# A change to a kernel

A Trainium2 kernel in raw Bass. Each change is traced through the code before it is run; then its result is given, and at the end why.

## The inputs

The reference program's inputs, by name, type and shape:

~~~text
x: float32 [16, 128, 128]
ctx_1024: float32 [16, 128, 128]
g_xattn: float32 [4]
g_ffn: float32 [4]
L0_xattn_W_proj: float32 [128, 128]
L0_xattn_b_proj: float32 [128]
L0_ffn_Wg: float32 [128, 8]
L0_ffn_W1: float32 [8, 128, 256]
L0_ffn_W2: float32 [8, 128, 256]
L0_ffn_W3: float32 [8, 256, 128]
L1_xattn_gamma_x: float32 [128]
L1_xattn_beta_x: float32 [128]
L1_xattn_gamma_l: float32 [128]
L1_xattn_beta_l: float32 [128]
L1_xattn_Wq: float32 [128, 512]
L1_xattn_Wkv: float32 [128, 1024]
L1_xattn_Wo: float32 [512, 128]
L1_ffn_router_w: float32 [16, 128]
L1_ffn_router_bias: float32 [16]
L1_ffn_up_proj: float32 [16, 128, 64]
L1_ffn_gate_proj: float32 [16, 128, 64]
L1_ffn_down_proj: float32 [16, 64, 128]
L1_ffn_sh_gate: float32 [128, 128]
L1_ffn_sh_up: float32 [128, 128]
L1_ffn_sh_down: float32 [128, 128]
L2_xattn_W_q: float32 [128, 128]
L2_xattn_b_q: float32 [128]
L2_xattn_W_k: float32 [128, 128]
L2_xattn_b_k: float32 [128]
L2_xattn_W_v: float32 [128, 128]
L2_xattn_b_v: float32 [128]
L2_xattn_W_out: float32 [128, 128]
L2_xattn_b_out: float32 [128]
L2_ffn_W_r: float32 [128, 128]
L2_ffn_W_k: float32 [128, 128]
L2_ffn_W_v: float32 [128, 128]
L2_ffn_mu_r: float32 [128]
L2_ffn_mu_k: float32 [128]
L3_xattn_Wq: float32 [128, 128]
L3_xattn_bq: float32 [128]
L3_xattn_Wk: float32 [128, 128]
L3_xattn_bk: float32 [128]
L3_xattn_Wv: float32 [128, 128]
L3_xattn_bv: float32 [128]
L3_xattn_Wo: float32 [128, 128]
L3_xattn_bo: float32 [128]
L3_ffn_Wr: float32 [8, 128]
L3_ffn_W1: float32 [8, 512, 128]
L3_ffn_b1: float32 [8, 512]
L3_ffn_W2: float32 [8, 128, 512]
L3_ffn_b2: float32 [8, 128]
~~~

## The kernel

This version passes the check below. Parts that the changes do not touch are left out, as marked.

~~~python
import concourse.bass as bass
from concourse import mybir
from contextlib import ExitStack
import numpy as np
FP32 = mybir.dt.float32
BF16 = mybir.dt.bfloat16
FP32R = mybir.dt.float32r
U32 = mybir.dt.uint32
I32 = mybir.dt.int32
ALU = mybir.AluOpType
ACT = mybir.ActivationFunctionType
AX = mybir.AxisListType
B, T, D = 16, 128, 128
EPS = 1e-5
# ... lines 15 to 26 left out
SHARE = B * T
REGIONS = (E0 + 1, E1 + 1)
LINE = D + 4
RING = 8
LINES = 6
# ... lines 32 to 47 left out
def views(tile, parts):
    at, out = 0, {}
# ... lines 50 to 58 left out
def at(tile, b):
    if isinstance(b, int):
        return tile[:, b, :]
    return tile[:, bass.ds(b, 1), :].rearrange("p o n -> p (o n)")
def wait(eng, sem, value):
    if not isinstance(value, int) or value > 0:
        eng.wait_ge(sem, value)
def wait_apart(eng, k, sem, value):
    wait(eng, sem, value)
    if not isinstance(value, int):
        eng.sem_inc(k.passed, 1)
def walk(eng, stages):
    lags = [lag for _, lag in stages]
    for t in range(min(lags), max(lags) + B):
        for stage, lag in stages:
            if 0 <= t - lag < B:
                stage(t - lag, (t - lag) % 2)
def keep_warm(nc, k, bank, columns, times=1):
    for _ in range(times):
        nc.tensor.matmul(k.bank[:, bank, 0:columns], k.c["ident"], k.consts_t[:, 0:columns], start=True, stop=True)
# ... lines 79 to 82 left out
    s.raw_stats, s.stats, s.var_eps, s.rstd = sems.new(prefix, "raw_stats stats var_eps rstd")
    return s
class Sublayer:
    def __init__(self, nc, core):
        self.nc, self.core, self.held, self.following, self.cleared = nc, core, [], [], False
    def new(self, prefix, text, following=False):
        made = [self.nc.alloc_semaphore(f"{prefix}_{name}") for name in text.split()]
        if following:
            self.following += made
        else:
            self.held += made
        return made
# ... lines 95 to 109 left out
def set_up(nc, ctx, k, a):
    def sb(name, shape, dt=FP32):
        return ctx.enter_context(nc.sbuf_tensor(name, shape, dt))
# ... lines 113 to 155 left out
    k.half = sb("half_and_eps", [128, 2])
    k.logits = sb("logits", [128, B, E1])
    k.shares = sb("expert_shares", [128, 2, B])
# ... lines 159 to 162 left out
    k.small = sb("small", [128, 256])
# ... lines 164 to 186 left out
def layer_norm_steps(nc, k, sem, st, mv, rstd, twice=False):
    def statistics(dve, src, s, n, used):
# ... lines 189 to 191 left out
        nc.vector.bn_aggr(mv[:, s, :], st[:, s, :]).then_inc(sem.stats, 1)
    def deviation(pool, s, n):
        wait(pool, sem.stats, n)
        if twice:
            nc.gpsimd.tensor_scalar(rstd[:, s, 0:1], mv[:, s, 1:2], 1.0 + EPS, EPS * EPS, ALU.mult,
                                    ALU.add).then_inc(sem.var_eps, 1)
        else:
            nc.gpsimd.tensor_tensor(rstd[:, s, 0:1], mv[:, s, 1:2], k.half[:, 1:2], ALU.add).then_inc(sem.var_eps, 1)
        wait(pool, sem.var_eps, n)
        nc.gpsimd.tensor_tensor(rstd[:, s, 1:2], rstd[:, s, 0:1], k.half[:, 0:1], ALU.pow).then_inc(sem.rstd, 1)
    def normalise(dve, dst, src, s, n):
        wait(dve, sem.rstd, n)
        return nc.vector.tensor_scalar(dst, src, mv[:, s, 0:1], rstd[:, s, 1:2], ALU.subtract, ALU.mult)
    return statistics, deviation, normalise
def routing_steps(nc, k, s, ld, n, layer):
    def choose(dve, b):
        wait(dve, s.logits_out, b + 1)
        nc.vector.max(k.top8[:, b, :], k.logits[:, b, 0:n]).then_inc(s.top, 1)
        wait(dve, s.top, b + 1)
        nc.vector.max_index(k.topi[:, b, :], k.top8[:, b, :], k.logits[:, b, 0:n]).then_inc(s.top_index, 1)
# ... lines 212 to 216 left out
    def place(dve, b, ranks):
        wait(dve, s.ranked, b + 1)
        wait(dve, s.slots, b)
        nc.vector.tensor_tensor(k.prod[:, :, 0:n], k.pick[:, b % 2, :, 0:n], over(ranks, 2, 1),
                                ALU.mult).then_inc(s.picked, 1)
        wait(dve, s.picked, b + 1)
        with nc.allow_low_precision(reason="one term of each sum is not zero, a whole number under 2**24"):
            nc.vector.tensor_reduce(k.slots[:, b, :], k.prod[:, :, 0:n], AX.X, ALU.add).then_inc(s.slots, 1)
    def rank(pe, b, ranks):
        wait(pe, s.pick, b + 1)
        wait(pe, s.marked, 2)
        wait(pe, s.counted, b)
        wait(pe, s.picked, b)
        nc.tensor.matmul(ranks, k.ones[:, 0, :], k.hist[:, 0, 0:n], start=True, stop=False)
        nc.tensor.matmul(ranks, k.ones[:, 0, :], k.hist[:, 1, 0:n], start=False, stop=False)
        nc.tensor.matmul(ranks, k.ones[:, 1, :], k.pick[:, b % 2, 0, 0:n], start=False, stop=False)
        nc.tensor.matmul(ranks, k.ones[:, 1, :], k.pick[:, b % 2, 1, 0:n], start=False, stop=True).then_inc(s.ranked, 1)
    def begin(pool):
        nc.gpsimd.iota(k.hist[:, 0, 0:n], [[SHARE // T, n]], base=0, channel_multiplier=0,
                       allow_small_or_imprecise_dtypes=True).then_inc(s.marked, 1)
        nc.gpsimd.memset(k.hist[:, 1, 0:n], 0.0).then_inc(s.marked, 1)
        if layer == 2:
            nc.gpsimd.iota(k.marks[:, :, :], [[2 * T, B], [1, 2]], base=TAGS, channel_multiplier=2,
                           allow_small_or_imprecise_dtypes=True).then_inc(s.marked, 1)
        pool.wait_ge(s.marked, 3 if layer == 2 else 2)
    def count(pool, b):
        wait(pool, s.ranked, b + 1)
        nc.gpsimd.tensor_tensor(k.hist[:, :, 0:n], k.hist[:, :, 0:n], k.pick[:, b % 2, :, 0:n],
                                ALU.add).then_inc(s.counted, 1)
    def mark(pool, b):
        wait(pool, ld.sent[b % LINES], lines_sent(layer, b))
# ... lines 248 to 256 stand in the diff
    return choose, place, rank, begin, count, mark, send
ROUTING = "top top_index pick picked slots ranked counted marked tagged"
def routing_names(sems, prefix, s):
    (s.top, s.top_index, s.pick, s.picked, s.slots, s.ranked, s.counted, s.marked, s.tagged) = sems.new(prefix, ROUTING)
def line_free(dve, s, ld, layer, b):
    wait(dve, s.xT2, b + 1 - LINES)
    wait(dve, ld.sent[b % LINES], lines_sent(layer, b))
def blocks_stored(layers, slot):
    return 16 * sum((2 * SHARE // T + n - 1 - slot + RING - 1) // RING for n in (E0, E1)[:layers])
def late_steps(nc, k, s, ld, layer):
    def fetch(pool, b):
        if b == 0:
            for slot in range(RING):
                pool.wait_ge(ld.stored[slot], blocks_stored(layer + 1, slot))
        wait(pool, s.late, b - 1)
        for j in range(2):
            nc.gpsimd.indirect_dma_start(k.late[:, b % 2, j, :], None, k.regions[layer],
                                         bass.IndirectOffsetOnAxis(k.slots[:, b, j:j + 1], 0)).then_inc(ld.late[b % 2], 16)
    def add_late(dve, b):
        wait(dve, ld.late[b % 2], 32 * (B // 2 * layer + b // 2 + 1))
        for j in range(2):
            wait(dve, s.half, b + 1) if j else None
            nc.vector.scalar_tensor_tensor(k.x[:, b, :], k.late[:, b % 2, j, 0:D], k.shares[:, j, b:b + 1], k.x[:, b, :],
                                           ALU.mult, ALU.add).then_inc(s.late if j else s.half, 1)
        wait(dve, s.late, b + 1)
    return fetch, add_late
def lines_sent(layer, b):
    return 32 * ((B - b % LINES + LINES - 1) // LINES * layer + b // LINES)
def norm_scratch(tile, at_):
    st = split(tile[:, at_:at_ + 12], 6)
    mv = split(tile[:, at_ + 12:at_ + 16], 2)
    rstd = split(tile[:, at_ + 16:at_ + 20], 2)
    return st, mv, rstd
# ... lines 290 to 375 left out
        for n, first in enumerate((0, L1D)):
# ... lines 377 to 384 left out
def small_head_attention(nc, sems, k, tag, src, masked, project, w_out, tg, tgb, w_gate, n_gate, ld, a, following=None):
# ... lines 386 to 393 left out
    MA, MB, PT = 6, 7, 4
# ... lines 395 to 403 left out
    xh2 = split(w[:, 4864:5120], D)
# ... lines 405 to 408 left out
    first = norm_scratch(k.small, 64)
# ... lines 410 to 421 left out
        s.half, s.late = sems.new(tag, "half late")
# ... lines 423 to 428 left out
    with nc.Block() as block:
        @block.sync
        def _(sp):
            sems.clear_last(sp)
            if not project:
                first_load.sync(sp)
                half = SHARE // 128 * LINE // 2
# ... lines 436 to 457 left out
        def _(pe):
            def scores(first):
                def stage(b, sl):
                    wait(pe, s.q, b + 1)
                    wait(pe, s.keys, b + 1)
                    wait(pe, s.shifted, b * 2 + (first // 2 - 1))
                    if masked and b == 0 and first == 0:
                        pe.wait_ge(s.masked, 2)
                    for g in range(first, first + 2):
                        rows_ = slice(32 * g, 32 * g + 32)
                        last = nc.tensor.matmul(bank[:, g, :], qT[rows_, sl, :],
                                                kx[rows_, sl, :, :].rearrange("p j t -> p (j t)"),
                                                start=True, stop=not masked)
                    if masked:
                        for g in range(first, first + 2):
                            for near, far in ((0, WINDOW), (WINDOW, 0)):
                                rows_ = slice(near, near + WINDOW)
                                last = nc.tensor.matmul(split(bank[rows_, g, :], T)[:, :, far:far + WINDOW],
                                                        k.maskb[rows_, near:near + WINDOW],
                                                        split(k.maskb[rows_, 128:], T)[:, :, far:far + WINDOW],
                                                        start=False, stop=True)
                    last.then_inc(s.scores, 1)
                return stage
# ... lines 481 to 490 left out
            def probs(first):
                def stage(b, sl):
                    wait(pe, s.exp, b + 1)
                    for g in range(first, first + 2):
                        wait(pe, s.pT, b * NG + (g - 1))
                        if g == 0:
                            wait(pe, s.ots, b)
                        if not project and b == 0 and g == 0:
                            pe.wait_ge(s.ctxT, 4)
                        for j in range(HG):
                            h = g * HG + j
                            last = nc.tensor.transpose(bank[:, PT + g % 2, j * T:(j + 1) * T],
                                                       k.e[:, sl, h * T:(h + 1) * T], c["ident"])
                        last.then_inc(s.ptr, 1)
                return stage
# ... lines 506 to 508 left out
            def next_T(b, sl):
# ... lines 510 to 515 left out
            def ranks(b, sl):
# ... lines 517 to 520 left out
            def in_T(b, sl):
# ... lines 522 to 526 left out
            def pv(b, sl):
                wait(pe, s.pT, b * NG + NG)
                wait(pe, s.vpad, b + 1)
                for g in range(NG):
                    for j in range(HG):
                        h = g * HG + j
                        last = nc.tensor.matmul(bank[32 * j:32 * j + 32, PT, g * T:(g + 1) * T], vpad[:, sl, h, :],
                                                k.pT[:, h * T:(h + 1) * T], start=True, stop=True)
                last.then_inc(s.pv, 1)
# ... lines 536 to 543 left out
            def busy(b, sl):
                if b < 3:
                    first_load.keep_busy(pe, 1)
            def logits(b, sl):
# ... lines 548 to 571 left out
        def _(dve):
# ... lines 573 to 581 left out
            def maximum(half):
                def stage(b, sl):
                    wait(dve, s.scores, b * 2 + (half + 1))
                    nc.vector.tensor_reduce(mx[:, sl, 8 * half:8 * half + 8],
                                            bank[:, 2 * half:2 * half + 2, :].rearrange("p g (j t) -> p (g j) t", j=HG),
                                            AX.X, ALU.max).then_inc(s.max, 1)
                return stage
            def shift(half):
                def stage(b, sl):
                    wait(dve, s.max, b * 2 + (half + 1))
                    wait(dve, s.ptr, b * NG - NG)
                    nc.vector.tensor_tensor(split(k.e[:, sl, 1024 * half:1024 * half + 1024], T),
                                            bank[:, 2 * half:2 * half + 2, :].rearrange("p g (j t) -> p (g j) t", j=HG),
                                            over(mx[:, sl, 8 * half:8 * half + 8], T, 2), ALU.subtract).then_inc(s.shifted, 1)
# ... lines 596 to 603 left out
            def add(b, sl):
# ... lines 605 to 639 left out
        def _(pool):
            def dev_in(b, sl):
                dev1(pool, sl, b + 1)
            def bias(b, sl):
# ... lines 644 to 666 left out
            def sent(b, sl):
# ... lines 668 to 682 left out
        def _(act):
# ... lines 684 to 696 left out
            def next_T(b, sl):
# ... lines 698 to 700 left out
            def in_T(b, sl):
# ... lines 702 to 718 left out
            def logits(b, sl):
# ... lines 720 to 766 left out
def latent_attention(nc, sems, k, ld, following):
# ... lines 768 to 770 left out
     s.logits, s.inv, s.max, s.nmax, s.kept, s.halved) = sems.new("a1", """
# ... lines 772 to 774 left out
    MA, MB, PT = 6, 7, 4
# ... lines 776 to 788 left out
    sc, sl2, so = (norm_names(sems, "a1_" + n) for n in ("ctx", "lat", "out"))
# ... lines 790 to 792 left out
    s.half, s.late = sems.new("a1", "half late")
# ... lines 794 to 798 left out
    SCALE = L1D ** -0.5
# ... lines 800 to 802 left out
    with nc.Block() as block:
# ... lines 804 to 808 left out
        def _(pe):
            def in_T(b, sl):
# ... lines 811 to 815 left out
            def scores(group):
                def stage(b, sl):
                    wait(pe, s.q, b + 1)
                    wait(pe, s.k_ctx, b + 1)
                    wait(pe, s.k_lat, b + 1)
                    wait(pe, s.exp, L1H * b)
                    for dims in range(2):
                        for r in range(4):
                            rows_ = slice(32 * r, 32 * r + 32)
                            last = nc.tensor.matmul(bank[:, r, group * 256:group * 256 + 256],
                                                    qT[rows_, sl, 2 * dims + group, :], kT[rows_, sl, 2 * dims + group, :],
                                                    start=dims == 0, stop=dims == 1)
                    last.then_inc(s.scores, 1)
                return stage
            def project(weight, part, done, gate):
                def stage(b, sl):
                    gate(b)
                    for p in range(L1P):
                        last = nc.tensor.matmul(bank[:, MA, p * T:(p + 1) * T], by_half[weight][:, p * 128:(p + 1) * 128],
                                                kvT[:, sl, part * T:(part + 1) * T], start=True, stop=True)
                    last.then_inc(done, 1)
                return stage
            k_ctx = project("wk1", 0, s.k1, lambda b: wait(pe, s.kvT, b + 1))
            k_lat = project("wk1", 1, s.k3, lambda b: (wait(pe, s.t1, b + 1), wait(pe, s.t2, b + 1)))
            query = project("wq1", 1, s.q1, lambda b: wait(pe, s.k_lat, b + 1))
            def values(i):
                def stage(b, sl):
                    wait(pe, s.q, b + 1) if i == 0 else wait(pe, s.v, 2 * b + 1)
                    nc.tensor.matmul(bank[:, MA, :], kvT[:, sl, i * T:(i + 1) * T], k.w["wv1"], start=True,
                                     stop=True).then_inc(s.v1, 1)
                return stage
            def probs(g0):
                def stage(b, sl):
                    for g in range(g0, g0 + 2):
                        wait(pe, s.norm, b * L1H + 2 * g + 2)
                        wait(pe, s.pT, b * 4 + (g - 1))
                        if g == 0:
                            wait(pe, s.oT, b)
                        for j in range(4):
                            n = g * 4 + j
                            last = nc.tensor.transpose(bank[:, PT + g % 2, j * T:(j + 1) * T],
                                                       k.e[:, sl, n * T:(n + 1) * T], c["ident"])
                        last.then_inc(s.ptr, 1)
                return stage
            def pv(p0):
                def stage(b, sl):
                    pv_pairs(b, sl, p0)
                return stage
            def pv_pairs(b, sl, p0):
# ... lines 865 to 874 left out
                if p0:
                    last.then_inc(s.pv, 1)
            def out(b, sl):
# ... lines 878 to 881 left out
                for p in range(L1P):
                    last = nc.tensor.matmul(bank[:, MB, 0:D], oT[:, p * 128:(p + 1) * 128],
                                            k.w["wo1"][:, p * D:(p + 1) * D], start=p == 0, stop=p == L1P - 1)
                last.then_inc(s.out, 1)
            def next_T(b, sl):
                wait(pe, s.xh2, b + 1)
# ... lines 888 to 891 left out
                nc.tensor.transpose(bank[:, MB, 128:256], k.line[:, b % LINES, 0, 0:D], c["ident"]).then_inc(s.xT2, 1)
            def logits(b, sl):
                wait(pe, s.xs2, b + 1)
                wait(pe, s.logits_out, b)
                nc.tensor.matmul(bank[:, MB, 256:256 + E1], xs2[:, sl, :], k.w["wg1"], start=True,
                                 stop=True).then_inc(s.logits, 1)
            def ranks(b, sl):
                wait(pe, s.logits_out, min(b + 2, B))
                rank(pe, b, bank[:, MB, 320:320 + E1])
            def shared_gate(q):
                def stage(b, sl):
                    if b == B - 1:
                        then.shared_gate(pe, q)
                return stage
# ... lines 906 to 918 stand in the diff
            def normalise(b, sl):
                wait(dve, s.exp, L1H * b + L1H)
                nc.vector.reciprocal(inv[:, sl, :], sums[:, sl, :]).then_inc(s.inv, 1)
                wait(dve, s.inv, b + 1)
                for h in range(L1H):
                    part = k.e[:, sl, h * 256:(h + 1) * 256]
                    nc.vector.tensor_scalar(part, part, inv[:, sl, h:h + 1], None, ALU.mult).then_inc(s.norm, 1)
            def rope_cos(b, sl):
                wait(dve, s.k1, b + 1)
                wait(dve, s.k_ctx, b)
                nc.vector.tensor_tensor(split(t1, T), split(bank[:, MA, :], T), over(c["cos"], L1P, 1),
                                        ALU.mult).then_inc(s.t1, 1)
            def rope_sin(b, sl):
                wait(dve, s.k1, b + 1)
                wait(dve, s.k_ctx, b)
                nc.vector.tensor_tensor(split(t2, T), split(bank[:, MA, :], T), over(c["sin"], L1P, 1),
                                        ALU.mult).then_inc(s.t2, 1)
            def maximum(b, sl):
                wait(dve, s.scores, 2 * b + 2)
# ... lines 938 to 942 left out
            def values(b, sl):
                wait(dve, s.v1, 2 * b + 1)
                wait(dve, s.pv, b - 2)
                nc.vector.tensor_copy(v[b % 3][:, 0, :], bank[:, MA, :]).then_inc(s.v, 1)
            def add(b, sl):
                wait(dve, s.out, b + 1)
                wait(dve, s.lh, b + 1)
                nc.vector.scalar_tensor_tensor(at(k.x, b), bank[:, MB, 0:D], tg, at(k.x, b), ALU.mult,
                                               ALU.add).then_inc(s.added, 1)
            def stats_in(b, sl):
                add_late(dve, b)
                stats_l(dve, at(k.x, b), sl, b + 1, s.lh)
                stats_c(dve, at(k.ctx, b), sl, b + 1, s.ch)
            def norm_in(b, sl):
                wait(dve, s.inT, b - 1)
                norm_l(dve, lh[:, sl, :], at(k.x, b), sl, b + 1).then_inc(s.lh, 1)
                norm_c(dve, ch[:, sl, :], at(k.ctx, b), sl, b + 1).then_inc(s.ch, 1)
            def stats_out(b, sl):
                wait(dve, s.added, b + 1)
                stats_o(dve, at(k.x, b), sl, b + 1, s.xh2)
            def norm_out(b, sl):
                line_free(dve, s, ld, 1, b)
                norm_o(dve, k.line[:, b % LINES, :, 0:D], over(k.x[:, b, :], 2, 1), sl, b + 1).then_inc(s.xh2, 1)
            def chosen(b, sl):
                choose(dve, b)
            def placed(b, sl):
                place(dve, b, bank[:, MB, 320:320 + E1])
            def logits(b, sl):
                wait(dve, s.logits, b + 1)
                nc.vector.tensor_tensor(at(k.logits, b)[:, 0:E1], bank[:, MB, 256:256 + E1], k.rows["router_bias"],
                                        ALU.add).then_inc(s.logits_out, 1)
            add_bias(dve)
            walk(dve, [(normalise, 4), (rope_sin, 2), (rope_cos, 2), (norm_out, 6), (add, 5), (maximum, 3),
# ... lines 976 to 979 left out
        def _(pool):
# ... lines 981 to 985 left out
            def rope_add(b, sl):
                wait(pool, s.t1, b + 1)
                wait(pool, s.t2, b + 1)
                wait(pool, s.scores, 2 * (b - 1))
                now, turned = split(t1, T), split(t2, T)
                nc.gpsimd.tensor_tensor(kT[:, sl, 0:2, 0:T], now[:, 0:2, :], turned[:, 2:4, :], ALU.subtract)
                nc.gpsimd.tensor_tensor(kT[:, sl, 2:4, 0:T], now[:, 2:4, :], turned[:, 0:2, :], ALU.add).then_inc(s.k_ctx, 1)
# ... lines 993 to 998 left out
            def sent(b, sl):
# ... lines 1000 to 1008 left out
        def _(act):
            def in_T(b, sl):
# ... lines 1011 to 1016 left out
            def probs(g0):
                def stage(b, sl):
                    for g in range(g0, g0 + 2):
                        wait(act, s.ptr, b * 4 + (g + 1))
                        if g == 0:
                            wait(act, s.pv, b)
                        nc.scalar.activation(k.pT[:, g * 512:(g + 1) * 512], bank[:, PT + g % 2, :],
                                             ACT.Copy).then_inc(s.pT, 1)
                return stage
            def k_lat(b, sl):
                wait(act, s.k3, b + 1)
                wait(act, s.scores, 2 * (b - 1))
                nc.scalar.activation(kT[:, sl, :, T:2 * T], split(bank[:, MA, :], T), ACT.Copy).then_inc(s.k_lat, 1)
            def query(b, sl):
                wait(act, s.q1, b + 1)
                wait(act, s.scores, 2 * (b - 1))
                nc.scalar.activation(qT[:, sl, :, :], split(bank[:, MA, :], T), ACT.Copy).then_inc(s.q, 1)
            def exps(b, sl):
# ... lines 1035 to 1037 left out
                for h in range(L1H):
                    nc.scalar.activation(k.e[:, sl, h * 256:(h + 1) * 256],
                                         bank[:, h // 2, (h % 2) * 256:(h % 2) * 256 + 256], ACT.Exp,
                                         bias=nmx[:, sl, h:h + 1], scale=SCALE,
                                         accum_out=sums[:, sl, h:h + 1]).then_inc(s.exp, 1)
            def next_T(b, sl):
                wait(act, s.xT2, b + 1)
                wait(act, s.kept, b - 1)
                wait(act, s.logits, b - 1)
                nc.scalar.activation(xs2[:, sl, :], bank[:, MB, 128:256], ACT.Copy).then_inc(s.xs2, 1)
            def outputs(b, sl):
                wait(act, s.pv, b + 1)
                wait(act, s.out, b)
                nc.scalar.activation(oT, bank[:, PT, :], ACT.Copy).then_inc(s.oT, 1)
            def values(b, sl):
                wait(act, s.v1, 2 * b + 2)
                wait(act, s.pv, b - 2)
                nc.scalar.activation(v[b % 3][:, 1, :], bank[:, MA, :], ACT.Copy).then_inc(s.v, 1)
# ... lines 1056 to 1064 left out
            walk(act, [(in_T, 0), (outputs, 3), (probs(0), 2), (k_lat, 0), (probs(2), 2), (next_T, 4), (query, 0),
                       (exps, 1), (values, 0)])
            then.scalar(act)
def expert_layer(nc, sems, k, tag, a, ld, layer, n, hidden, gated, ups, downs, gate, loaded, routed, table_bank):
    shared = layer == 1
    biased = not gated
    narrow = layer == 1
    tile = expert_tiles(k, max(hidden, 128), n, biased)
    s = Semaphores()
    (s.sums, s.steps, s.share, s.share_exp, s.xT, s.xT_out, s.up, s.hidT, s.y, s.y_out) = sems.new(tag, """
        sums steps share share_exp xT xT_out up hidT y y_out""", True)
    if gated:
        s.act, = sems.new(tag, "act", True)
    s.copied, = sems.new(tag, "copied", True)
    if shared:
        s.sg, s.su, s.sgate, s.sh, s.sy, s.sadd, s.padded = sems.new(tag, "sg su sgate sh sy sadd padded", True)
    if layer == 2:
        (s.b2, s.to, s.scaled, s.summed, s.table) = sems.new(tag, "b2 to scaled summed table", True)
        both = sems.new(tag, "both0 both1 both2 both3 both4 both5 both6 both7", True)
    got, put = ld.got, ld.put
    got_from = [blocks_stored(layer, slot) for slot in range(RING)]
    bank, nb = k.bank, tile.blocks
    linear = layer < 2
    region = k.regions[layer % 2]
    stored_from = [blocks_stored(layer, slot) for slot in range(RING)]
    chunks = max(1, hidden // 128)
    hidden_ring = 3
    wide = 2 * hidden if gated else hidden
    down_at = wide if gated else 0
    row_i, off_up, off_own = k.rows_i[0:1, :], k.offs_i[0:1, 0, :], k.offs_i[0:1, 1, :]
    up_step = wide + chunks * D if gated else hidden
# ... lines 1096 to 1102 stand in the diff
    scaled = bank[:, :, 0:2 * D].rearrange("p q (j d) -> p q j d", j=2)
    why = "the table holds row numbers and offsets bounded by the number of experts"
    def registers(kind, ap, top):
        _, values = nc.values_load_multi_w_load_instructions(ap, engines=(kind,), min_val=0, max_val=top,
                                                             skip_runtime_bounds_check_because=why)
        return values
# ... lines 1109 to 1115 left out
    def sync(sp):
# ... lines 1117 to 1119 left out
        rows_ = list(registers(mybir.EngineType.SP, row_i[:, 0:8], REGIONS[layer % 2] * SHARE - T))
        for slot in range(LINES):
            sp.wait_ge(ld.sent[slot], lines_sent(layer + 1, slot))
        def load(m):
            if m > 0 and m % 8 == 0:
                c8 = min(8, nb - m)
                rows_.extend(registers(mybir.EngineType.SP, row_i[:, m:m + c8], REGIONS[layer % 2] * SHARE - T))
# ... lines 1127 to 1136 left out
        if layer == 2:
# ... lines 1138 to 1158 left out
    def shared_gate(pe, q):
        if q == 0:
            pe.wait_ge(loaded[0], loaded[1])
        pe.wait_ge(routed.kept, 4 * q + 4)
        if q > 1:
            pe.wait_ge(s.sgate, q - 1)
        shared_in(pe, q, "sh_gate", 0, s.sg)
    def shared_up(pe, q):
# ... lines 1167 to 1256 left out
    def copy_weights(engine, kind, copy, offs, unit):
        engine.wait_ge(loaded[0], loaded[1])
        def step(m):
            if m == len(offs):
                c8 = min(8, nb - m)
                table, top = (off_up, (n - 1) * up_step) if unit == 1 else (off_own, (n - 1) * PER)
# ... lines 1263 to 1270 left out
    def scalar(act):
# ... lines 1272 to 1336 left out
        if layer < 2:
            exp_gap(act)
        else:
            act.wait_ge(s.share, SHARE_ALL)
            for q in range(B // 2):
                act.wait_ge(both[q], 16)
                for j in range(2):
                    nc.scalar.activation(scaled[:, q, j, :], tile.both[:, 2 * q + 1, j, :], ACT.Copy,
                                         scale=k.shares[:, j, 2 * q + 1:2 * q + 2]).then_inc(s.scaled, 1)
    def vector(dve):
# ... lines 1347 to 1350 left out
        v.tensor_tensor(tile.over_limit, count_at.broadcast_to([n, SHARE // T]), k.limits[0:n, :], ALU.is_gt).then_inc(s.steps, 1)
        dve.wait_ge(s.steps, OVER)
        v.tensor_reduce(tile.need, tile.over_limit, AX.X, ALU.add).then_inc(s.steps, 1)
        dve.wait_ge(s.steps, NEED)
        v.tensor_scalar(tile.coef, tile.need, -float(T), float(SHARE), ALU.mult, ALU.add).then_inc(s.steps, 1)
# ... lines 1356 to 1358 left out
        v.tensor_tensor(tile.past, k.numbers[0:n, 0, 0:nb], end_at.broadcast_to([n, nb]), ALU.is_ge).then_inc(s.steps, 1)
        dve.wait_ge(s.sums, TABLE)
        v.tensor_tensor(k.rows_i[0:1, 0:nb], line_at, k.numbers[0:1, 1, 0:nb], ALU.add).then_inc(s.steps, 1)
# ... lines 1362 to 1383 left out
        assert shared_step[0] == SHARE_GAP
        def shares():
            dve.wait_ge(s.share_exp, 1)
            share(v.tensor_scalar(den, ex, 1.0, None, ALU.add))
            share(v.reciprocal(den, den))
# ... lines 1389 to 1396 stand in the diff
        def hidden_out(m):
            dve.wait_ge(s.act, m + 1)
            if m >= hidden_ring:
                dve.wait_ge(s.y, m - hidden_ring + 1)
            if narrow:
# ... lines 1402 to 1412 left out
        def result(m):
# ... lines 1414 to 1420 left out
                v.tensor_copy(tile.y[:, m % RING, :], bank[:, 6 + m % 2, 0:D]).then_inc(s.y_out, 1)
                return
            v.tensor_tensor(tile.y[:, m % RING, :], bank[:, 6 + m % 2, 0:D], tile.b2[:, bass.ds(offs[m] * (D // PER), D)],
                            ALU.add).then_inc(s.y_out, 1)
        if layer == 2:
# ... lines 1426 to 1431 stand in the diff
            if t < nb:
                if gated:
                    hidden_out(t)
                if not linear:
                    destination(t)
            if t >= 2:
                result(t - 2)
        if layer < 2:
            shares()
        else:
            for q in range(B // 2):
                own, other = k.x[:, 2 * q, :], k.x[:, 2 * q + 1, :]
                dve.wait_ge(both[q], 16)
                for j in range(2):
                    if j:
                        dve.wait_ge(s.summed, 4 * q + 1)
                    v.scalar_tensor_tensor(own, tile.both[:, 2 * q, j, :], k.shares[:, j, 2 * q:2 * q + 1], own,
                                           ALU.mult, ALU.add).then_inc(s.summed, 1)
# ... lines 1450 to 1452 left out
                    v.tensor_tensor(other, scaled[:, q, j, :], other, ALU.add).then_inc(s.summed, 1)
    def gpsimd(pool):
        if linear:
            for slot in range(LINES):
                pool.wait_ge(ld.sent[slot], lines_sent(layer + 1, slot))
# ... lines 1458 to 1477 left out
    programs.shared_gate, programs.shared_up = shared_gate, shared_up
    return programs
def receptance_layer(nc, sems, k):
    s = Semaphores()
    (s.xh, s.xs, s.xT, s.kr, s.rk, s.ka, s.tt, s.kv, s.cleared, s.sg, s.added, s.scaled) = sems.new("f2", """
# ... lines 1483 to 1489 left out
    stats, dev, norm = layer_norm_steps(nc, k, sn, *norm_scratch(k.small, 0))
    tg = k.tg[:, 6:7]
    with nc.Block() as block:
# ... lines 1493 to 1496 left out
        def _(pe):
            def in_T(b, sl):
# ... lines 1499 to 1514 left out
            def busy(b, sl):
                if b < 4:
                    keep_warm(nc, k, 6, 256)
# ... lines 1518 to 1520 left out
        def _(act):
# ... lines 1522 to 1525 left out
            def in_T(b, sl):
# ... lines 1527 to 1548 left out
        def _(dve):
            def stats_in(b, sl):
                stats(dve, at(k.x, b), sl, b + 1, s.xh)
            def norm_in(b, sl):
                wait(dve, s.xT, b - 1)
                norm(dve, xh[:, sl, :], at(k.x, b), sl, b + 1).then_inc(s.xh, 1)
# ... lines 1555 to 1559 left out
            def add(b, sl):
                wait(dve, s.tt, b + 1)
                wait(dve, s.xh, b + 1)
                nc.vector.scalar_tensor_tensor(at(k.x, b), tt[:, sl, :], tg, at(k.x, b), ALU.mult,
                                               ALU.add).then_inc(s.added, 1)
            walk(dve, [(add, 7), (gated, 6), (stats_in, 0), (norm_in, 1)])
def correlation_block(nc, sems, k, ld, scratch_g, scratch_c):
    s = Semaphores()
    (s.xh, s.xhT, s.xT, s.qk_out, s.qkv, s.g2, s.g, s.mean, s.m, s.all_mean, s.eq,
     s.eqT, s.eqT_out, s.rank, s.exT, s.exT_out, s.cr, s.pen, s.ex, s.biased, s.sent0, s.sent1,
     s.cr2, s.sent_c, s.step, s.vm, s.vs) = sems.new("c3", """
        xh xhT xT qk_out qkv g2 g mean m all_mean eq eqT eqT_out rank exT exT_out cr pen
        ex biased sent0 sent1 cr2 sent_c step vm vs""")
    skewed = sems.new("c3", "skew0 skew1 skew2 skew3")
# ... lines 1574 to 1590 left out
    stats, dev, norm = layer_norm_steps(nc, k, sn, *norm_scratch(k.small, 0))
    with nc.Block() as block:
        @block.tensor
        def _(pe):
            def in_T(b, sl):
# ... lines 1596 to 1602 left out
            def products(b, sl):
                wait(pe, s.qk_out, b + 1)
                wait(pe, s.g2, b - 1)
                nc.tensor.matmul(bank[:, 4 + sl, 0:T], at(k.keys3, b), qT[:, sl, :], start=True, stop=True).then_inc(s.g, 1)
# ... lines 1607 to 1610 left out
            def mirror(q):
                for b in range(4 * q, 4 * q + 4):
                    last = nc.tensor.matmul(bank[:, q, (b % 4) * T:(b % 4 + 1) * T], c["mirror"], at(k.values3, b),
# ... lines 1614 to 1617 left out
                    pe.wait_ge(s.qk_out, B)
                if b >= B - 2:
                    mirror(b - (B - 2))
            def busy(b, sl):
                if b < 4:
# ... lines 1623 to 1645 stand in the diff
                wait(act, s.xT, b + 1)
                wait(act, s.qkv, b - 1)
                nc.scalar.activation(xhT[:, sl, :], bank[:, sl, 0:T], ACT.Copy).then_inc(s.xhT, 1)
            def qk(b, sl):
                wait(act, s.qkv, b + 1)
                wait(act, s.g, b - 1)
                nc.scalar.activation(qT[:, sl, :], bank[:, 2 + sl, 0:T], ACT.Identity, bias=cols["b3q"]).then_inc(s.qk_out, 1)
            walk(act, [(qk, 2), (in_T, 0)])
# ... lines 1654 to 1659 left out
            nc.scalar.activation(ex, tmp, ACT.Exp, bias=least[:, 0:1], scale=-1.0, accum_out=rs[:, 0:1]).then_inc(s.ex, 1)
# ... lines 1661 to 1665 left out
        def _(pool):
            def dev_in(b, sl):
                dev(pool, sl, b + 1)
            def bias(b, sl):
                wait(pool, s.xh, b + 1)
                nc.gpsimd.tensor_tensor(at(k.x, b), at(k.x, b), k.tgb[:, 2, :], ALU.add).then_inc(s.biased, 1)
            walk(pool, [(dev_in, 0), (bias, 2)])
        @block.sync
        def _(sp):
# ... lines 1675 to 1686 left out
            walk(sp, [(send, 0), (load, 2)])
# ... lines 1688 to 1692 left out
        def _(dve):
            def stats_in(b, sl):
                stats(dve, at(k.x, b), sl, b + 1, s.xh)
            def norm_in(b, sl):
                wait(dve, s.xT, b - 1)
                norm(dve, xh[:, sl, :], at(k.x, b), sl, b + 1).then_inc(s.xh, 1)
# ... lines 1699 to 1702 left out
            walk(dve, [(twice, 5), (stats_in, 0), (norm_in, 1)])
# ... lines 1704 to 1717 left out
            step(v.tensor_reduce(ngt[:, 0:1], gt, AX.X, ALU.add))
            dve.wait_ge(s.eqT, 1)
            v.tensor_copy(eqT, bank[:, 5, 128:128 + B]).then_inc(s.eqT_out, 1)
            step(v.tensor_scalar(ties[:, 0:1], ngt[:, 0:1], -1.0, float(TOP_SHIFTS), ALU.mult, ALU.add))
            step(v.tensor_scalar(below, gt, MASKED, -MASKED, ALU.mult, ALU.add))
# ... lines 1723 to 1725 left out
            step(v.scalar_tensor_tensor(pen, sel, MASKED, below, ALU.mult, ALU.add))
# ... lines 1727 to 1730 left out
            step(v.reciprocal(ri[:, 0:1], rs[:, 0:1]))
# ... lines 1732 to 1735 left out
def roll_block(nc, sems, k, ld, following):
    s = Semaphores()
    (s.xs2, s.agg_out, s.agg, s.added, s.out, s.xh2, s.xT2, s.logits_out, s.logits) = sems.new("r3", """
        xs2 agg_out agg added out xh2 xT2 logits_out logits""")
    c, bank, w = k.c, k.bank, k.work
    mirrored = split(k.e[:, 1, :], T)
# ... lines 1742 to 1747 stand in the diff
    st, mv, rstd = split(k.small[:, 0:24], 6), split(k.small[:, 24:32], 2), split(k.small[:, 32:40], 2)
    stats, dev, norm = layer_norm_steps(nc, k, so, st, mv, rstd)
    tg = k.tg[:, 3:4]
    with nc.Block(no_gpsimd_drain=True) as block:
        @block.sync
        def _(sp):
            sems.clear_last(sp)
            then.sync(sp)
        @block.gpsimd
# ... lines 1757 to 1771 stand in the diff
            def aggregate(b, sl):
                wait(pe, s.agg_out, b - 1)
                if b in PARTS:
                    pe.wait_ge(ld.circ[PARTS.index(b)], 16)
                nc.tensor.matmul(bank[:, sl, 0:T], mirrored[:, b, :], at(circ, b), start=True, stop=True).then_inc(s.agg, 1)
# ... lines 1777 to 1780 left out
            def next_T(b, sl):
                wait(pe, s.xh2, b + 1)
# ... lines 1783 to 1785 left out
            def ranks(b, sl):
                wait(pe, s.xs2, min(b + 2, B))
                rank(pe, b, bank[:, 5 - sl, 256:256 + E3])
            def logits(b, sl):
                wait(pe, s.xs2, b + 1)
# ... lines 1791 to 1798 stand in the diff
        def _(act):
            def aggregated(b, sl):
                wait(act, s.agg, b + 1)
                wait(act, s.out, b - 1)
                nc.scalar.activation(agg[:, sl, :], bank[:, sl, 0:T], ACT.Copy).then_inc(s.agg_out, 1)
            def next_T(b, sl):
                wait(act, s.xT2, b + 1)
# ... lines 1806 to 1819 stand in the diff
            def add(b, sl):
                wait(dve, s.out, b + 1)
                nc.vector.scalar_tensor_tensor(at(k.x, b), bank[:, 2 + sl, 0:D], tg, at(k.x, b), ALU.mult,
# ... lines 1823 to 1836 stand in the diff
                if b == B - 1:
                    return
                wait(dve, s.marked, 3)
                wait(dve, s.counted, b)
                wait(dve, s.ranked, b + 1)
                nc.vector.tensor_tensor(k.hist[:, :, 0:E3], k.hist[:, :, 0:E3], k.pick[:, sl, :, 0:E3],
                                        ALU.add).then_inc(s.counted, 1)
            def placed(b, sl):
                place(dve, b, bank[:, 5 - sl, 256:256 + E3])
            walk(dve, [(spread_out, 1), (add, 0), (placed, 4), (counted, 4), (stats_out, 0), (norm_out, 2),
                       (chosen, 3)])
            then.vector(dve)
def flamingo_layers(nc, a, out, until=8):
    ctx = ExitStack()
    with ctx:
# ... lines 1852 to 1860 left out
        ld.ctx = [ctx.enter_context(nc.semaphore(f"dma_ctx_{n}")) for n in range(4)]
# ... lines 1862 to 1865 left out
        ld.sent = [ctx.enter_context(nc.semaphore(f"dma_lines_{n}")) for n in range(LINES)]
# ... lines 1867 to 1971 left out
~~~

## The check

Each version is built for the chip and then run in the instruction-level simulator with its race detector on. The run must end, and the outputs must be finite and agree with the reference within bounds. A version can fail by a data race, a semaphore race, a deadlock, NaN or inf, wrong values, a read of memory that it has not written, or a refusal by the build. The simulator fills memory that was never written with NaN and refuses most reads of bytes that still belong to an earlier tile.

## Change 1, to the kernel above

~~~diff
--- before.py
+++ after.py
@@ -248,9 +248,6 @@
         nc.gpsimd.tensor_copy(k.line[:, b % LINES, :, D:D + 1], k.marks[:, b, :].unsqueeze(2)).then_inc(s.tagged, 1)
     def send(pool, b):
         wait(pool, s.slots, b + 1)
-        wait(pool, s.xh2, b + 1)
-        if layer == 2:
-            wait(pool, s.tagged, b + 1)
         for j in range(2):
             nc.gpsimd.indirect_dma_start(k.regions[layer % 2], bass.IndirectOffsetOnAxis(k.slots[:, b, j:j + 1], 0),
                                          k.line[:, b % LINES, j, :], None).then_inc(ld.sent[b % LINES], 16)
@@ -906,13 +903,19 @@
             def shared_up(b, sl):
                 if b == B - 1:
                     then.shared_up(pe, 0)
+            def busy(first, columns):
+                def stage(b, sl):
+                    if first <= b < 2:
+                        keep_warm(nc, k, MB, columns)
+                return stage
             products(pe)
             pe.wait_ge(ld.weights[2], 16)
             pe.wait_ge(s.halved, 4)
             done(pe)
-            walk(pe, [(scores(0), 1), (in_T, 0), (scores(1), 1), (k_ctx, 0), (out, 3), (shared_gate(0), 3),
-                      (probs(0), 2), (k_lat, 0), (probs(2), 2), (next_T, 4), (query, 0), (pv(0), 2), (values(0), 0),
-                      (logits, 4), (pv(2), 2), (values(1), 0), (ranks, 5), (shared_up, 3), (shared_gate(1), 4)])
+            walk(pe, [(scores(0), 1), (in_T, 0), (busy(0, 256), 0), (scores(1), 1), (k_ctx, 0), (busy(0, 512), 0), (out, 3),
+                      (shared_gate(0), 3), (probs(0), 2), (k_lat, 0), (busy(0, 256), 0), (probs(2), 2), (next_T, 4),
+                      (query, 0), (busy(0, 256), 0), (pv(0), 2), (values(0), 0), (busy(0, 256), 0), (logits, 4), (pv(2), 2),
+                      (values(1), 0), (ranks, 5), (shared_up, 3), (shared_gate(1), 4)])
             then.tensor(pe)
         @block.vector
         def _(dve):
@@ -1096,7 +1099,7 @@
     assert gated or chunks * D == up_step
     downs = ups if gated else downs
     PER = 4
-    FRONT = 6 if layer == 2 else 3
+    FRONT = 5 if layer == 2 else 3
     xT = k.xT[:, :, :].rearrange("p b t -> p (b t)")
     count_at, end_at = bank[0:n, table_bank, 0:1], bank[0:n, table_bank, 1:2]
     line_at, expert_at = bank[0:1, table_bank, 64:64 + nb], bank[0:1, table_bank, 128:128 + nb]
@@ -1389,8 +1392,6 @@
             share(v.tensor_scalar(k.shares[:, 0, :], den, gate, None, ALU.mult))
             share(v.tensor_tensor(k.shares[:, 1, :], ex, k.shares[:, 0, :], ALU.mult))
             assert shared_step[0] == SHARE_ALL
-        if layer == 2:
-            shares()
         offs = []
         if biased:
             dve.wait_ge(s.b2, 16)
@@ -1426,6 +1427,7 @@
             copied = copy_weights(dve, mybir.EngineType.DVE, v.tensor_copy, offs, up_step // PER)
             for m in range(COPIES - 1):
                 copied(m)
+            shares()
         for t in range(nb + 2):
             if layer == 2 and t + COPIES - 1 < nb:
                 copied(t + COPIES - 1)
@@ -1623,23 +1625,19 @@
                     keep_warm(nc, k, 7, 256)
             keep_warm(nc, k, 7, 512, 2)
             walk(pe, [(products, 3), (in_T, 0), (busy, 0), (project, 1), (means, 10), (mirrors, 6)])
-            keep_warm(nc, k, 4, 256)
             pe.wait_ge(s.m, 1)
             nc.tensor.matmul(bank[0:B, 7, 0:T], c["mean"][0:B, :], m, start=True, stop=True).then_inc(s.all_mean, 1)
-            keep_warm(nc, k, 4, 256)
             pe.wait_ge(s.eq, 1)
             nc.tensor.transpose(bank[:, 5, 128:128 + B], eq, c["ident"][0:B, 0:B]).then_inc(s.eqT, 1)
-            keep_warm(nc, k, 4, 256)
             pe.wait_ge(s.eqT_out, 1)
             nc.tensor.matmul(bank[0:B, 5, 256:256 + T], eqT, c["earlier"], start=True, stop=True).then_inc(s.rank, 1)
             mirror(2)
             pe.wait_ge(s.ex, 1)
             nc.tensor.transpose(bank[:, 6, 128:128 + B], ex, c["ident"][0:B, 0:B]).then_inc(s.exT, 1)
-            keep_warm(nc, k, 4, 256)
             pe.wait_ge(s.exT_out, 1)
             nc.tensor.matmul(bank[0:B, 6, 256:256 + T], exT, c["mirror"], start=True, stop=True).then_inc(s.cr, 1)
             mirror(3)
-            keep_warm(nc, k, 4, 512, 2)
+            keep_warm(nc, k, 4, 512)
         @block.scalar
         def _(act):
             def in_T(b, sl):
@@ -1742,6 +1740,7 @@
     circ = k.pT[:, :].rearrange("p (b t) -> p b t", b=B)
     agg, xs2 = (split(w[:, 256 * n:256 * (n + 1)], 128) for n in (1, 3))
     so = norm_names(sems, "r3_out")
+    s.root, s.table = sems.new("r3", "root table")
     routing_names(sems, "r3", s)
     choose, place, rank, begin, count, mark, send = routing_steps(nc, k, s, ld, E3, 2)
     then = following(s)
@@ -1757,15 +1756,8 @@
         def _(pool):
             def sent(b, sl):
                 send(pool, b)
-            def deviations(b, sl):
-                if b % 2 == 0:
-                    two = slice(b % 4, b % 4 + 2)
-                    wait(pool, so.var_eps, b + 2)
-                    wait(pool, s.xh2, b - 2)
-                    nc.gpsimd.tensor_tensor(rstd[:, two, 1:2], rstd[:, two, 0:1],
-                                            k.half[:, 0:1].unsqueeze(1).broadcast_to([T, 2, 1]), ALU.pow).then_inc(so.rstd, 2)
             begin(pool)
-            walk(pool, [(deviations, 0), (sent, 2)])
+            walk(pool, [(sent, 0)])
             then.gpsimd(pool)
         @block.tensor
         def _(pe):
@@ -1791,8 +1783,8 @@
                 wait(pe, s.logits_out, b)
                 nc.tensor.matmul(bank[:, 6, 0:E3], xs2[:, sl, :], k.w["wg3"], start=True, stop=True).then_inc(s.logits, 1)
             def busy(b, sl):
-                keep_warm(nc, k, 7, 256)
-            keep_warm(nc, k, 7, 512, 3)
+                keep_warm(nc, k, 7, 192)
+            keep_warm(nc, k, 7, 512, 2)
             walk(pe, [(ranks, 6), (aggregate, 1), (logits, 5), (busy, 1), (out, 1), (next_T, 4), (busy, 4)])
             then.tensor(pe)
         @block.scalar
@@ -1806,14 +1798,21 @@
                 wait(act, s.logits, b - 1)
                 nc.scalar.activation(xs2[:, sl, :], bank[:, 4 + sl, 0:T], ACT.Copy).then_inc(s.xs2, 1)
             def logits(b, sl):
-                wait_apart(act, k, s.logits, b + 1)
+                wait(act, s.tagged, b + 1)
+                wait(act, s.logits, b + 1)
                 nc.scalar.activation(at(k.logits, b)[:, 0:E3], bank[:, 6, 0:E3], ACT.Copy).then_inc(s.logits_out, 1)
+            def root(b, sl):
+                wait(act, so.stats, b + 1)
+                wait(act, so.rstd, b - 3)
+                nc.scalar.activation(rstd[:, b % 4, 0:1], mv[:, b % 4, 1:2], ACT.Sqrt,
+                                     bias=k.half[:, 1:2]).then_inc(s.root, 1)
             def marked(b, sl):
                 wait(act, s.marked, 3)
                 wait(act, ld.sent[b % LINES], lines_sent(2, b))
                 nc.scalar.activation(k.line[:, b % LINES, :, D:D + 1], k.marks[:, b, :].unsqueeze(2),
                                      ACT.Copy).then_inc(s.tagged, 1)
-            walk(act, [(logits, 5), (next_T, 4), (marked, 4), (aggregated, 0)])
+            nc.scalar.activation(k.small[:, 250:251], k.half[:, 1:2], ACT.Sqrt).then_inc(s.table, 1)
+            walk(act, [(root, 2), (logits, 5), (next_T, 4), (marked, 4), (aggregated, 0)])
             then.scalar(act)
         @block.vector
         def _(dve):
@@ -1823,14 +1822,14 @@
                                                ALU.add).then_inc(s.added, 1)
             def stats_out(b, sl):
                 wait(dve, s.added, b + 1)
-                stats(dve, at(k.x, b), b % 4, b + 1, so.var_eps)
+                stats(dve, at(k.x, b), b % 4, b + 1, s.root)
             def norm_out(b, sl):
                 line_free(dve, s, ld, 2, b)
                 norm(dve, k.line[:, b % LINES, :, 0:D], over(k.x[:, b, :], 2, 1), b % 4,
                      b + 1).then_inc(s.xh2, 1)
             def spread_out(b, sl):
-                wait(dve, so.stats, b + 1)
-                nc.vector.tensor_scalar(rstd[:, b % 4, 0:1], mv[:, b % 4, 1:2], EPS, None, ALU.add).then_inc(so.var_eps, 1)
+                wait(dve, s.root, b + 1)
+                nc.vector.reciprocal(rstd[:, b % 4, 1:2], rstd[:, b % 4, 0:1]).then_inc(so.rstd, 1)
             def chosen(b, sl):
                 choose(dve, b)
             def counted(b, sl):
~~~

### Trace

1. The diff, hunk by hunk.
 - `send` loses its waits on `s.xh2` and, for layer 2, `s.tagged`.
 - Latent attention: `busy` stages add `keep_warm` matmuls into bank `MB`, lag 0, b = 0 and 1.
 - Expert layer: `FRONT` 6 to 5 for layer 2. `shares()` moves behind the first copies.
 - Correlation: five single `keep_warm` calls go and the last one shrinks.
 - Roll, Pool: `deviations` goes and `sent` gets lag 0.
 - Roll, PE: smaller warm matmuls.
 - Roll, ACT: `root`, a table preload into `k.small[:, 250:251]`, and a `tagged` wait in `logits`; `s.root` and `s.table` are new.
 - Roll, DVE: `stats` guarded by `s.root`; `spread_out` becomes a reciprocal.

2. Can `send` read `k.line` before the norm has written it? The norm increments `s.xh2`. PE `next_T` does `wait(pe, s.xh2, b + 1)`, ACT waits `s.xT2`, PE `logits` waits `s.xs2`, the evacuation waits `s.logits`, and `choose` waits `s.logits_out, b + 1`. Then come pick, `rank`, `ranked`, `place` and `s.slots`. Pool waits `s.slots, b + 1`. For b = 0, slots = 1 implies xh2 = 1; for b = 15, slots = 16 implies xh2 = 16. The norm writes both j copies in one instruction, so the second line is covered in the printed layers 1 and 2. The layer 0 norm is not printed, but it uses the same routing closures.

3. Can `send` read column D before the tag? In layer 2, ACT `marked` writes it and increments `s.tagged`. ACT `logits` now does `wait(act, s.tagged, b + 1)` before incrementing `s.logits_out`, so the chain of step 2 carries the tag. On the queue, `marked` (lag 4) for b is issued one trip before `logits` (lag 5) for b, so the wait does not block itself. The reuse of a line is still held by `ld.sent[b % LINES]` in both `line_free` and `marked`.

4. Does `busy` in latent attention overwrite a live bank? `MA, MB, PT = 6, 7, 4`, so the target is bank 7, at t = 0 and 1. `out` (lag 3) first writes bank 7 at t = 3; `next_T` and `logits` come at t = 4, `ranks` at t = 5. Score banks are 0 to 3, `probs` and `pv` use 4 and 5, and projections and values use 6. PE writes land in program order by the Trainium skill's PSUM page, and `out` opens with `start=p == 0`, so cleared bits do no harm. The destination of `in_T` is left out. Its result fills the 256 columns of `kvT`, while bank 7 columns 0 to 255 already belong to `out` and `next_T`; nothing printed places it there. This remains the unseen part. `products(pe)` precedes and PE waits `s.halved, 4` before the walk.

5. Expert layer. `shares()` waits `s.share_exp` and gives `SHARE_ALL`, which printed ACT code waits for only near its end, before scaling. The moved call still precedes the DVE final sums that read `k.shares`, and its own increments are unchanged in number. Could the initial copies need the shares? Printed `copy_weights` waits on `loaded`, and nothing printed links it to shares. The uses of `FRONT` are left out; layers below 2 run with 3.

6. Correlation: the removed matmuls wrote bank 4 with no semaphore, and none carried a wait. The waits ahead of `mirror` and the transposes are kept. Closed.

7. Roll deadlock test. DVE trip t runs spread_out(t-1), add(t), placed(t-4), counted(t-4), stats_out(t), norm_out(t-2), chosen(t-3). ACT trip t runs root(t-2), logits(t-5), next_T(t-4), marked(t-4), aggregated(t). PE trip t runs ranks(t-6), aggregate(t-1), logits(t-5), out(t-1), next_T(t-4).
 First trips: DVE at t = 1 waits root 1, which is ACT trip 2. ACT must finish aggregated(1), fed by PE aggregate(1) at PE trip 2, which waits `agg_out` 0. PE out(0) needs agg_out of block 0 only. It is met.

8. Middle: DVE trip 9 is held in spread_out(8), needing ACT trip 10. ACT trip 9 needs logits(4), next_T(5), marked(5), aggregated(9). PE aggregate(9) is at PE trip 10, behind ranks(4). That waits xs2 6 (ACT next_T(5), earlier in ACT trip 9) and pick 5 (chosen(4) at DVE trip 7); both arrive. PE next_T(5) needs norm_out(5) from DVE trip 7. marked(5) has no earlier sender.
 DVE trip 8 placed(4) needs ranks(4), thus ACT next_T(5) in trip 9 behind root(7), whose stats(7) came in DVE trip 7. chosen(4) at DVE trip 7 needs ACT logits(4) in trip 9, again behind root(7); stats_out(7) and norm_out(5) both precede chosen in that trip. No cycle.
 Last: spread_out(15) at DVE trip 16 needs ACT trip 17. ACT has no aggregated there, and logits(11) is fed by PE trip 16, whose next_T(12) needs norm_out(12) from DVE trip 14. It ends. Pool sends only follow `s.slots`.

9. Roll scratch. root(b) reads mv slot b % 4 after `so.stats` b+1, and writes rstd column 0 after `so.rstd` b-3, meaning reciprocal(b-4) has read it. Reciprocal(b) waits root b+1; the norm waits rstd b+1 and gets one increment per block, where Pool formerly gave two per pair. Could reciprocal(b) overwrite column 1 under norm(b-4)? Both are DVE; norm(b-4) is issued at trip b-2, before the stats(b) whose completion root(b) waits for, and the Trainium skill's PSUM page gives VectorE a strict FIFO queue. For stats reuse, slot b's root read is long over: at trip b+4, spread_out(b+3) has waited root b+4. Any guard in `statistics` up to n-1 is then already met.

10. Values and operands: sqrt(var + `k.half[:, 1:2]`) inverted equals the former pow, with EPS from the column the ordinary `deviation` uses. `ACT.Sqrt` on fp32 SBUF with a [128,1] bias is legal. The Trainium skill's ScalarE page measures sqrt within 58 ULP over [1,2), small here. `wait_apart` with an integer b was already a plain wait. The preload writes column 250 of 256; roll norm scratch ends at column 40, other users are left out. `s.table` has one increment and no waiter.

11. Forecast: no printed line fails. The riskiest new access is the Pool read of `k.line` without its direct waits, closed by `wait(act, s.tagged, b + 1)` and the `logits_out` to `slots` chain. The doubts left are the unprinted `in_T` bank and column 250. A pass is expected.

Verdict before the run: it passes the check (chance of passing: 77 in 100).

### Result

The version passed the check. It also gave the right result on a Trainium2 chip.

## Why change 1 passed

A near version deadlocked:

~~~text
DeadlockException: Deadlock detected!
simulate(): machine quiescent with 12 timeline(s) still parked — deadlock:
  Core 0: ACT waits for DVE, DVE waits for ACT.
  Core 0: ACT is stuck at I-18921 (EventSemaphore, just before kernel.py:1807): r3_out_stats (Sem208) is 4 and must be >= 5. DVE I-20581 (BNStatsAggregate, kernel.py:192) would add 1, but comes 11 instructions after I-20561, where DVE is stuck; 11 more instructions would add to it.
  Core 0: DVE is stuck at I-20561 (Max, kernel.py:209): r3_logits_out (Sem228) is 0 and must be >= 1. ACT I-18925 (Activation, kernel.py:1803) would add 1, but comes 3 instructions after I-18921, where ACT is stuck; 15 more instructions would add to it.
[cut]
~~~

From that version to this one:

~~~diff
--- before.py
+++ after.py
@@ -1813,5 +1813,5 @@
                                      ACT.Copy).then_inc(s.tagged, 1)
             nc.scalar.activation(k.small[:, 250:251], k.half[:, 1:2], ACT.Sqrt).then_inc(s.table, 1)
-            walk(act, [(root, 1), (logits, 5), (next_T, 4), (marked, 4), (aggregated, 0)])
+            walk(act, [(root, 2), (logits, 5), (next_T, 4), (marked, 4), (aggregated, 0)])
             then.scalar(act)
         @block.vector
~~~

It could most easily have broken in the roll block's stage order. ACT takes `root` before `logits` in each trip, while DVE takes `chosen` last. With `(root, 2)`, ACT trip 5 runs root(3) and needs `so.stats` >= 4. DVE's stats_out(0) to stats_out(3), in trips 0 to 3, supply that, and all are issued before chosen(0), which ends trip 3. ACT then goes on to logits(0), and `s.logits_out` reaches the 1 that chosen(0) waits for.

With `(root, 1)`, ACT trip 5 runs root(4) and needs 5. The fifth increment is stats_out(4) in DVE trip 4, behind chosen(0). The message shows this pair: `r3_out_stats` is 4 and must be >= 5 at ACT, and `r3_logits_out` is 0 and must be >= 1 at DVE's Max.

The rule is from the code, confirmed by the message: root(t-2) must need only statistics that DVE issues before the `chosen` that waits for ACT's `logits` of the same ACT trip. With lag 2, root(b) shares a trip with logits(b-3), and chosen(b-3) stands in DVE trip b, after stats_out(b). In the other direction, spread_out(b) in DVE trip b+1 waits for root(b) in ACT trip b+2. The work ahead of root(b) that is printed needs no DVE stage at or behind that wait.

The trace in hindsight. The forecast was right, and step 8 decided it: "chosen(4) at DVE trip 7 needs ACT logits(4) in trip 9, again behind root(7)", with stats_out(7) ahead of chosen(4). The near version breaks exactly that relation. Step 1 is false in "five single `keep_warm` calls go": four go, and a fifth call is shortened. Step 7 rested on the unprinted roll `out`. Step 4 left the bank of the latent `in_T` open, step 5 the uses of `FRONT`, step 9 the guard in `statistics`, and step 10 the contents of `k.half` and other users of column 250. The passing run shows no fault in any of them on the tested inputs, and the correct chip result agrees.

To carry over. When a stage moves to another engine in a lagged walk, check for its lag that the increment it waits for is issued before any wait of the producing engine that depends on a later stage of the same trip. Check the opposite wait with the same numbers.
